# Max-aggregation edge loop: lane and place constants moved into spare PSUM columns, one-hot rewritten as a two-tensor compare, and gather indices copied four groups at a time

A Trainium2 kernel in raw Bass, reviewed for correctness before it was run.

## The reference

~~~python
import numpy as np
import jax
import jax.numpy as jnp
def _softmax(x, axis=-1):
    return jax.nn.softmax(x, axis=axis)
def _gelu(x):
    return jax.nn.gelu(x, approximate=True)
def _silu(x):
    return jax.nn.silu(x)
def _sigmoid(x):
    return jax.nn.sigmoid(x)
def _layernorm(x, axis=-1, eps=1e-05):
    m = jnp.mean(x, axis=axis, keepdims=True)
    v = jnp.var(x, axis=axis, keepdims=True)
    return (x - m) / jnp.sqrt(v + eps)
def _scatter_add(tgt, idx, src, axis=0):
    return tgt.at[idx].add(src)
def _segment_sum(src, seg, n):
    return jax.ops.segment_sum(src, seg, n)
kernel_name = 'mk_gnn_preln_d2_gnn_r8_c8a63d'
def setup_inputs(seed: int=0):
    np.random.seed(seed)
    _w = jnp.asarray
    def _rec_inputs():
        import jax
        import jax.numpy as jnp
        _gk = jax.random.key(seed)
        x = -0.0003713 + 1 * jax.random.normal(jax.random.fold_in(_gk, 1), (12500, 128), jnp.float32)
        src = jax.random.randint(jax.random.fold_in(_gk, 2), (400000,), 0, 12500, jnp.int32)
        dst = jnp.minimum((12500 * jax.random.uniform(jax.random.fold_in(_gk, 3), (400000,)) ** 2.0).astype(jnp.int32), 99999)
        _o = jnp.argsort(dst, stable=True)
        src = src[_o]
        dst = dst[_o]
        edge_type_8 = jax.random.randint(jax.random.fold_in(_gk, 12), (400000,), 0, 8, jnp.int32)
        edge_weight = jax.random.uniform(jax.random.fold_in(_gk, 13), (400000,), jnp.float32, 0.0, 1)
        return (x, src, dst, edge_type_8, edge_weight)
    x, src, dst, edge_type_8, edge_weight = _rec_inputs()
    def _L0_gnn_setup():
        import jax, jax.numpy as jnp
        import numpy as np
        N = 12500
        E = 100000
        D = 128
        key = jax.random.key(seed)
        ks = jax.random.split(key, 12)
        s = lambda fan_in: 1.0 / np.sqrt(fan_in)
        return {'h': jax.random.normal(ks[0], (N, D), dtype=jnp.float32), 'w': jax.random.uniform(ks[1], (E,), dtype=jnp.float32), 'src': jax.random.randint(ks[2], (E,), 0, N, dtype=jnp.int32), 'dst': jax.random.randint(ks[3], (E,), 0, N, dtype=jnp.int32), 'W1': jax.random.uniform(ks[4], (2 * D + 1, D), jnp.float32, -s(2 * D + 1), s(2 * D + 1)), 'b1': jnp.zeros((D,), jnp.float32), 'W2': jax.random.uniform(ks[5], (D, D), jnp.float32, -s(D), s(D)), 'b2': jnp.zeros((D,), jnp.float32), 'U1': jax.random.uniform(ks[6], (2 * D, D), jnp.float32, -s(2 * D), s(2 * D)), 'c1': jnp.zeros((D,), jnp.float32), 'U2': jax.random.uniform(ks[7], (D, D), jnp.float32, -s(D), s(D)), 'c2': jnp.zeros((D,), jnp.float32)}
    _L0_gnn_all = _L0_gnn_setup()
    _L0_gnn_in = {k: v for k, v in _L0_gnn_all.items() if k in ('W1', 'b1', 'W2', 'b2', 'U1', 'c1', 'U2', 'c2')}
    del _L0_gnn_all
    def _L1_gnn_setup():
        import jax, jax.numpy as jnp
        import numpy as np
        N_NODES = 12500
        N_EDGES = 75000
        IN_FEAT = 128
        OUT_FEAT = 128
        NUM_RELS = 8
        NUM_BASES = 4
        key = jax.random.key(seed)
        ks = jax.random.split(key, 8)
        h = jax.random.normal(ks[0], (N_NODES, IN_FEAT), dtype=jnp.float32)
        weight = jax.random.normal(ks[1], (NUM_BASES, IN_FEAT, OUT_FEAT), dtype=jnp.float32) * (1.0 / np.sqrt(IN_FEAT))
        w_comp = jax.random.normal(ks[2], (NUM_RELS, NUM_BASES), dtype=jnp.float32) * (1.0 / np.sqrt(NUM_BASES))
        root_weight = jax.random.normal(ks[3], (IN_FEAT, OUT_FEAT), dtype=jnp.float32) * (1.0 / np.sqrt(IN_FEAT))
        bias = jnp.zeros((OUT_FEAT,), dtype=jnp.float32)
        src = jax.random.randint(ks[4], (N_EDGES,), 0, N_NODES, dtype=jnp.int32)
        dst = jax.random.randint(ks[5], (N_EDGES,), 0, N_NODES, dtype=jnp.int32)
        rel_type = jax.random.randint(ks[6], (N_EDGES,), 0, NUM_RELS, dtype=jnp.int32)
        return {'h': h, 'weight': weight, 'w_comp': w_comp, 'root_weight': root_weight, 'bias': bias, 'src': src, 'dst': dst, 'rel_type': rel_type}
    _L1_gnn_all = _L1_gnn_setup()
    _L1_gnn_in = {k: v for k, v in _L1_gnn_all.items() if k in ('weight', 'w_comp', 'root_weight', 'bias')}
    del _L1_gnn_all
    return {'x': x, 'src': src, 'dst': dst, 'edge_type_8': edge_type_8, 'edge_weight': edge_weight, 'L0_gnn_W1': _L0_gnn_in['W1'], 'L0_gnn_b1': _L0_gnn_in['b1'], 'L0_gnn_W2': _L0_gnn_in['W2'], 'L0_gnn_b2': _L0_gnn_in['b2'], 'L0_gnn_U1': _L0_gnn_in['U1'], 'L0_gnn_c1': _L0_gnn_in['c1'], 'L0_gnn_U2': _L0_gnn_in['U2'], 'L0_gnn_c2': _L0_gnn_in['c2'], 'L1_gnn_weight': _L1_gnn_in['weight'], 'L1_gnn_w_comp': _L1_gnn_in['w_comp'], 'L1_gnn_root_weight': _L1_gnn_in['root_weight'], 'L1_gnn_bias': _L1_gnn_in['bias']}
def reference(x, src, dst, edge_type_8, edge_weight, L0_gnn_W1, L0_gnn_b1, L0_gnn_W2, L0_gnn_b2, L0_gnn_U1, L0_gnn_c1, L0_gnn_U2, L0_gnn_c2, L1_gnn_weight, L1_gnn_w_comp, L1_gnn_root_weight, L1_gnn_bias):
    import jax
    import jax.numpy as jnp
    def _L0_gnn_ref(h, w, src, dst, W1, b1, W2, b2, U1, c1, U2, c2):
        import jax, jax.numpy as jnp
        import numpy as np
        N = 12500
        E = 100000
        D = 128
        n = h.shape[0]
        msg_in = jnp.concatenate([h[src], h[dst], w[:, None]], axis=1)
        msg = jax.nn.relu(msg_in @ W1 + b1) @ W2 + b2
        agg = jax.ops.segment_max(msg, dst, num_segments=n)
        deg = jax.ops.segment_sum(jnp.ones((dst.shape[0],), jnp.int32), dst, num_segments=n)
        agg = jnp.where((deg > 0)[:, None], agg, jnp.zeros((), h.dtype))
        upd_in = jnp.concatenate([h, agg], axis=1)
        return jax.nn.relu(upd_in @ U1 + c1) @ U2 + c2
    def _L1_gnn_ref(h, weight, w_comp, root_weight, bias, src, dst, rel_type):
        import jax, jax.numpy as jnp
        import numpy as np
        N_NODES = 12500
        N_EDGES = 75000
        IN_FEAT = 128
        OUT_FEAT = 128
        NUM_RELS = 8
        NUM_BASES = 4
        B, I, O = weight.shape
        R = w_comp.shape[0]
        W = (w_comp @ weight.reshape(B, I * O)).reshape(R, I, O)
        proj = jnp.einsum('ni,rio->nro', h, W)
        msg = proj[src, rel_type]
        agg = jax.ops.segment_sum(msg, dst, num_segments=h.shape[0])
        out = h @ root_weight + agg + bias
        return jax.nn.relu(out)
    h = jnp.maximum(_layernorm(x, axis=-1), 0.0)
    x = x + _L0_gnn_ref(h, edge_weight, src, dst, L0_gnn_W1, L0_gnn_b1, L0_gnn_W2, L0_gnn_b2, L0_gnn_U1, L0_gnn_c1, L0_gnn_U2, L0_gnn_c2)
    h = jnp.maximum(_layernorm(x, axis=-1), 0.0)
    x = x + _L1_gnn_ref(h, L1_gnn_weight, L1_gnn_w_comp, L1_gnn_root_weight, L1_gnn_bias, src, dst, edge_type_8)
    return x
_drawn_inputs = setup_inputs
def setup_inputs(seed=0):
    import zlib
    import numpy as np
    out = dict(_drawn_inputs(seed))
    spreads = {'L0_gnn_b1': (0.0, 0.8),
     'L0_gnn_b2': (0.0, 0.413),
     'L0_gnn_c1': (0.0, 0.1),
     'L0_gnn_c2': (0.0, 0.1),
     'L1_gnn_bias': (0.0, 0.539)}
    factors = {'edge_weight': 130.328, 'L0_gnn_W1': 3.807}
    for name, (base, spread) in spreads.items():
        noise = np.random.default_rng([zlib.crc32(name.encode()), seed]).standard_normal(out[name].shape)
        drawn = base * np.exp(spread * noise) if base else spread * noise
        out[name] = jnp.asarray(drawn.astype(out[name].dtype))
    for name, factor in factors.items():
        out[name] = (out[name] * factor).astype(out[name].dtype)
    return out
~~~

## The kernel before

This version passed the check below.

Parts that the change does not touch are left out, as marked.

~~~python
import concourse.bass as bass
from concourse import mybir
from contextlib import ExitStack
P = 128
GT = 4
GE = GT * P
GPI = 8
TPI = GT * GPI
AHEAD = 5
HOT = 2
LOGW = 6
W = 1 << LOGW
GPL = 16
LEAD = 8
QUAD = 4
def after(eng, sem, n):
    if not (isinstance(n, int) and n <= 0):
        eng.wait_ge(sem, n)
def there(k):
    return not (isinstance(k, int) and k < 0)
def gnn(nc, x, dst, first, last, src_cols, dst_cols, next_cols, type_cols, w, W1, b1, W2, b2, U1, c1, U2, c2,
        basis, comp_t, root, bias, out, n_real):
    fp32, bf16, i32 = mybir.dt.float32, mybir.dt.bfloat16, mybir.dt.int32
    ALU, ACT, AX = mybir.AluOpType, mybir.ActivationFunctionType, mybir.AxisListType
    RMAX = bass.bass_isa.ReduceOp.max
    NP, D = x.shape
    NT = NP // P
    ET = src_cols.shape[1]
    EP = ET * P
    ITERS = ET // TPI
    NGRP = ITERS * GPI
    NB, _, _ = basis.shape
    NR = comp_t.shape[1]
    CH = 7
    NCH = NT // CH
    CW = CH * P
    CA = 4 * P
    MP = 112
    MG = NGRP // MP
    HALF = 2 * GE
    EPS = 1e-5
    LOW = 3.0e38
    FAR = 2.0 ** 20
    assert NT % (2 * CH) == 0 and 7 * MG * GE // 2 <= NP and NGRP % MP == 0 and D == P and ITERS >= 3 and NCH >= 8
    p_tab = nc.dram_tensor("p_tab", (NP, D), fp32).ap()
    q_tab = nc.dram_tensor("q_tab", (NP + W, D), fp32).ap()
    h2_tab = nc.dram_tensor("h2_tab", (NP, D), fp32).ap()
    marks = nc.dram_tensor("marks", (2, EP), bf16).ap()
    relc_tab = nc.dram_tensor("relc_tab", (P, ET), bf16).ap()
# ... lines 50 to 55 left out
    def sem(name):
        return ctx.enter_context(nc.semaphore(name))
    def tensors(stack, tag=""):
        def sb(name, shape, dt):
            return stack.enter_context(nc.sbuf_tensor(name + tag, shape, dt))
        def ps(name, shape):
            return stack.enter_context(nc.psum_tensor(name + tag, shape, fp32))
# ... lines 63 to 86 left out
    def marks_memory(work):
        n = MG * GE
        dI, pI = work[:, 0:n].bitcast(i32), work[:, n:2 * n].bitcast(i32)
        b16 = work[:, 2 * n:2 * n + 3 * n // 2].bitcast(bf16)
# ... lines 91 to 109 left out
    def marks_vector(dve, m, ext, wide=False):
        dI, pI, cont, lowm, relb = (v[0:MP, :] for v in m)
        g3 = lambda v: v.rearrange("p (g e) -> p g e", e=GE)
        base = g3(dI)[:, :, 0:1].to_broadcast([MP, MG, GE])
        dve.wait_ge(dst_loaded, 16)
        dve.wait_ge(prev_loaded, 16)
        nc.vector.tensor_tensor(cont, dI, pI, ALU.is_equal).then_inc(mark_step, 1)
        dve.wait_ge(mark_step, 1)
        nc.vector.tensor_scalar(lowm, cont, -1.0, LOW, ALU.add, ALU.mult).then_inc(mark_step, 1)
# ... lines 119 to 121 left out
        if wide:
            dve.wait_ge(mark_step, 2)
            last = g3(dI)[:, :, GE - 1:GE].to_broadcast([MP, MG, GE])
            nc.vector.tensor_tensor(g3(cont), g3(dI), last, ALU.not_equal).then_inc(wide_step, 1)
            dve.wait_ge(wide_step, 1)
            nc.vector.tensor_scalar(cont, cont, FAR, W - 0.5, ALU.mult, ALU.add).then_inc(wide_step, 1)
            dve.wait_ge(wide_step, 2)
            dve.wait_ge(mark_step, 3)
            nc.vector.tensor_tensor(relb, relb, cont, ALU.min).then_inc(mark_step, 1)
        span = pI.bitcast(fp32)
        dve.wait_ge(mark_step, 2)
# ... lines 133 to 139 left out
    def marks_vector_places(dve, m, base_b, relc):
# ... lines 141 to 147 left out
        nc.vector.scalar_tensor_tensor(out=g3(relc), in0=g3(dcol), scalar=shift[:, 0:1],
                                       in1=base_b[:, :].unsqueeze(2).to_broadcast([P, NGRP, GT]),
                                       op0=ALU.add, op1=ALU.subtract).then_inc(cols_step, 1)
    def marks_vector_lasts(dve, m, relc, relL):
# ... lines 152 to 154 left out
        dve.wait_ge(cols_step, 3)
        nc.vector.tensor_scalar(relL[:, :], relL[:, :], -1.0, None, ALU.add).then_inc(cols_step, 1)
        dve.wait_ge(cols_step, 4)
    with ctx:
# ... lines 159 to 187 left out
        with ExitStack() as ph:
# ... lines 189 to 235 left out
            with nc.Block() as block:
                @block.sync
                def _(sp):
                    marks_sync(sp, m, base_b)
                    sp.dma_start(xa[:, :, :], x_rows).then_inc(x_loaded, 16)
                    sp.dma_start(w1ab[:, :, :], W1[0:2 * D, :].rearrange("(a p) d -> p a d", a=2)).then_inc(w1_loaded, 16)
                    sp.dma_start(idx0[:, :], src_cols).then_inc(idx_loaded, 16)
                    sp.dma_start(win[:, :], row(first)).then_inc(win_loaded, 16)
                    marks_sync_store(sp, m)
                    def step(i, u):
                        k = 2 * i + u
                        sp.wait_ge(pq_copied_a, k + 1)
                        sp.wait_ge(pq_copied_b, k + 1)
                        sp.dma_start(p_rows[:, bass.ds(k * CH, CH), :], pq[:, u, :, 0, :]).then_inc(p_stored[u], 16)
                        sp.dma_start(q_rows[:, bass.ds(k * CH, CH), :], pq[:, u, :, 1, :]).then_inc(q_stored[u], 16)
                    pairs(sp, step)
                    sp.wait_ge(pad_zeroed, 1)
# ... lines 253 to 260 left out
                @block.gpsimd
                def _(pool):
                    pool.memset(ident[:, :], 0.0).then_inc(ident_zeroed, 1)
                    pool.wait_ge(ident_zeroed, 1)
                    pool.affine_select(out=ident[:, :], in_=ident[:, :], compare_op=ALU.not_equal, fill=1.0,
                                       base=0, pattern=[[-1, P]], channel_multiplier=1).then_inc(ident_ready, 1)
                    pool.iota(lane[:, :], pattern=[[1, W]], base=0, channel_multiplier=0,
                              allow_small_or_imprecise_dtypes=True)
                    pool.iota(pidx[:, :], pattern=[[0, 1]], base=0, channel_multiplier=1,
                              allow_small_or_imprecise_dtypes=True)
                    pool.memset(shift[:, :], 0.0).then_inc(shift_set, 1)
                    pool.memset(zrow[:, :], 0.0).then_inc(pad_zeroed, 1)
                    pool.wait_ge(extent_ready, 2)
                    pool.partition_all_reduce(exta[:, :], ext[:, :], P, RMAX).then_inc(extent_joined, 1)
                @block.scalar
                def _(act):
# ... lines 277 to 284 left out
                    def relu(k):
                        act.wait_ge(h_transposed, k + 1)
                        after(act, pq_done, k)
                        nc.scalar.activation(hs[:, :], psH[:, 0:CW], ACT.Relu).then_inc(h_relu, 1)
                        nc.scalar.activation(hT[:, bass.ds(k * CW, CW)], psH[:, 0:CW], ACT.Relu).then_inc(h_kept, 1)
                    def copy_pq(k, u, n):
                        act.wait_ge(pq_done, k + 1)
# ... lines 292 to 296 left out
                    def step(i, u):
                        k = 2 * i + u
                        deviation(k, u)
                        if not (isinstance(k, int) and k + 1 >= NCH):
                            square(k + 1, 1 - u)
                        if there(k - 1):
# ... lines 303 to 307 left out
                def _(pe):
                    pe.wait_ge(ident_ready, 1)
                    pe.wait_ge(w1_loaded, 16)
                    def step(i, u):
# ... lines 312 to 320 left out
                        for t in range(CH):
                            ins = nc.tensor.matmul(psQ[:, t * 2 * D:(t + 1) * 2 * D], hs[:, t * P:(t + 1) * P],
                                                   w1ab[:, :, :].rearrange("p a d -> p (a d)"), start=True, stop=True)
                        ins.then_inc(pq_done, 1)
                    pairs(pe, step)
                @block.vector
                def _(dve):
# ... lines 328 to 331 left out
                    def center(k, u):
                        xc = xa[:, bass.ds(k * CH, CH), :]
                        nc.vector.tensor_reduce(xsum[:, u, :], xc, AX.X, ALU.add).then_inc(xsum_done, 1)
                        dve.wait_ge(xsum_done, k + 1)
                        if there(k - 2):
                            dve.wait_ge(h_transposed, k - 1)
                        nc.vector.scalar_tensor_tensor(out=hn[:, u, :, :], in0=xsum[:, u, :].unsqueeze(2).to_broadcast([P, CH, D]),
                                                       scalar=-1.0 / D, in1=xc, op0=ALU.mult, op1=ALU.add).then_inc(centered, 1)
                    def scale(k, u):
                        dve.wait_ge(std_done, k + 1)
                        nc.vector.reciprocal(rstd[:, u, :], std[:, u, :]).then_inc(rstd_done, 1)
                        dve.wait_ge(rstd_done, k + 1)
                        nc.vector.tensor_tensor(hn[:, u, :, :], hn[:, u, :, :], rstd[:, u, :].unsqueeze(2).to_broadcast([P, CH, D]),
                                                ALU.mult).then_inc(normed, 1)
                    def variance(k, u):
# ... lines 347 to 356 left out
                    def step(i, u):
                        k = 2 * i + u
                        variance(k, u)
                        if not (isinstance(k, int) and k + 1 >= NCH):
                            dve.nop(nofuse=True)
                            center(k + 1, 1 - u)
                        scale(k, u)
                        if there(k - 1):
                            copy_pq(k - 1, 1 - u, i - 1 + u)
                        if isinstance(k, int) and k == 1:
                            marks_vector_places(dve, m, base_b, relc[:, :])
                        if isinstance(k, int) and k == NCH - 2:
                            marks_vector_lasts(dve, m, relc[:, :], relL)
                    pairs(dve, step)
# ... lines 371 to 373 left out
                    dve.wait_ge(pass_step, 1)
                    nc.vector.tensor_scalar(extI[:, 1:2], extI[:, 0:1], LOGW, None, ALU.logical_shift_right).then_inc(pass_step, 1)
                    dve.wait_ge(pass_step, 2)
                    nc.vector.tensor_scalar(npass[0:1, 0:1], extI[0:1, 1:2], 1.0, None, ALU.add).then_inc(pass_step, 1)
                    dve.wait_ge(pass_step, 3)
        consts_loaded = sem("consts_loaded")
        w1c_loaded = sem("w1c_loaded")
        agg_zeroed = sem("agg_zeroed")
        idx_ready = sem("idx_ready")
        gathered = [sem(f"gathered{n}") for n in range(GPI)]
        qwin_loaded = [sem(f"qwin_loaded{n}") for n in range(GPI)]
        places_loaded = [sem(f"places_loaded{n}") for n in range(GPI // 2)]
        masks_loaded = [sem(f"masks_loaded{n}") for n in range(GPI // 2)]
        wgt_loaded = [sem(f"wgt_loaded{n}") for n in range(GPI // 2)]
        onehot_ready = sem("onehot_ready")
        z_done = sem("z_done")
        relu_done = sem("relu_done")
        msg_done = sem("msg_done")
        scanned = sem("scanned")
        back_done = sem("back_done")
        picks_ready = sem("picks_ready")
        picked = sem("picked")
        added = sem("added")
        tail_loaded = sem("tail_loaded")
        place_ready = sem("place_ready")
        edge_sems = [tail_loaded, place_ready, consts_loaded, w1c_loaded, agg_zeroed, idx_ready, *gathered, *qwin_loaded, *places_loaded,
                     *masks_loaded, *wgt_loaded, onehot_ready, z_done, relu_done, msg_done, scanned, back_done,
                     picks_ready, picked, added]
        def clear(sems):
            with nc.Block() as block:
                @block.gpsimd
                def _(pool):
                    pool.dma_reset()
                    for s in sems:
                        pool.sem_clear(s)
        def max_edges(tag, again, wide=False):
            WQ = W + wide
            with ExitStack() as ph:
                sb, ps = tensors(ph, tag)
                G = sb("G", [P, GPI, GT, D], fp32)
                Qw = sb("Qw", [WQ + 1, GPI, D], fp32)
                oh = sb("oh", [WQ + 1, GPI, GE], fp32)
                Z = sb("Z", [P, 2, GE], fp32)
                R = sb("R", [P, 2, GE], fp32)
                O = sb("O", [P, 2, GE], fp32)
                E = sb("E", [P, 2, GT, W], fp32)
                pl = sb("pl", [WQ, GPI // 2, HALF], bf16)
                mk = sb("mk", [P, GPI // 2, HALF], bf16)
                idxs = sb("idxs", [P, GPI, GT], i32)
                w2 = sb("w2", [P, D], fp32)
                b1c = sb("b1c", [P, 1], fp32)
                b2b = sb("b2b", [P, D], fp32)
                place = sb("place", [P, 1], fp32)
                if wide:
                    tail = sb("tail", [1, NGRP], i32)
                psZ = ps("psZ", [P, 2, GE])
                psM = ps("psM", [P, 2, GE])
                psB = ps("psB", [P, 2, GE])
                psE = ps("psE", [P, 2, GE])
                with nc.Block() as block:
                    @block.sync
                    def _(sp):
                        for s in range(GPI):
                            sp.dma_start(Qw[WQ:WQ + 1, s, :], W1[2 * D:2 * D + 1, :]).then_inc(w1c_loaded, 16)
                        sp.dma_start(w2[:, :], W2).then_inc(consts_loaded, 16)
                        sp.dma_start(b1c[:, :], col(b1)).then_inc(consts_loaded, 16)
                        sp.dma_start(b2b[:, :], b2.partition_broadcast(P)).then_inc(consts_loaded, 16)
                        if wide:
                            sp.dma_start(tail[:, :], row(last)).then_inc(tail_loaded, 16)
                            sp.wait_ge(tail_loaded, 16)
                        def step(i, s):
                            k = GPI * i + s
                            if there(k - GPI):
                                sp.wait_ge(z_done, k - GPI + 1 + (s % 2 == 0))
                            sp.nop(nofuse=True)
                            r0 = sp.value_load(win[0:1, bass.ds(k, 1)], min_val=0, max_val=NP)
                            sp.dma_start(Qw[0:W, s, :], q_tab[bass.ds(r0, W), :]).then_inc(qwin_loaded[s], 16)
                            if wide:
                                r1 = sp.value_load(tail[0:1, bass.ds(k, 1)], min_val=0, max_val=NP)
                                sp.dma_start(Qw[W:WQ, s, :], q_tab[bass.ds(r1, 1), :]).then_inc(qwin_loaded[s], 16)
                            if s % 2 == 0:
                                h = s // 2
                                sp.dma_start(oh[WQ:WQ + 1, s:s + 2, :].rearrange("p a e -> p (a e)"),
                                             row(w)[:, bass.ds(k * GE, HALF)]).then_inc(wgt_loaded[h], 16)
                                if there(k - GPI):
                                    sp.wait_ge(scanned, k - GPI + 3)
                                    sp.nop(nofuse=True)
                                sp.dma_start(pl[:, h, :], marks[0, bass.ds(k * GE, HALF)].partition_broadcast(WQ)
                                             ).then_inc(places_loaded[h], 16)
                                sp.dma_start(mk[:, h, :], marks[1, bass.ds(k * GE, HALF)].partition_broadcast(P)
                                             ).then_inc(masks_loaded[h], 16)
                        sweep(sp, step)
                    @block.gpsimd
                    def _(pool):
                        def step(i, s):
                            k = GPI * i + s
                            pool.wait_ge(idx_ready, k + 1)
                            pool.nop(nofuse=True)
                            if there(k - GPI):
                                pool.wait_ge(z_done, k - GPI + 1)
                                pool.nop(nofuse=True)
                            for j in range(GT):
                                pool.indirect_dma_start(G[:, s, j, :], None, p_tab,
                                                        bass.IndirectOffsetOnAxis(ap=idxs[:, s, j:j + 1], axis=0)
                                                        ).then_inc(gathered[s], 16)
                        sweep(pool, step)
                    @block.tensor
                    def _(pe):
                        pe.wait_ge(consts_loaded, 48)
                        pe.wait_ge(w1c_loaded, 16 * GPI)
                        def z(i, s):
                            k, b = GPI * i + s, s % 2
                            if there(k - 2):
                                pe.wait_ge(relu_done, k - 1)
                            pe.wait_ge(gathered[s], 16 * GT * (i + 1))
                            for j in range(GT):
                                nc.tensor.matmul(psZ[:, b, j * P:(j + 1) * P], G[:, s, j, :], ident[:, :], is_transpose=True,
                                                 start=j == 0, stop=False)
                            pe.wait_ge(onehot_ready, k + 1)
                            pe.wait_ge(wgt_loaded[s // 2], 16 * (i + 1))
                            pe.wait_ge(qwin_loaded[s], (16 + 16 * wide) * (i + 1))
                            nc.tensor.matmul(psZ[:, b, :], Qw[:, s, :], oh[:, s, :], start=False, stop=True).then_inc(z_done, 1)
                        def msg(k, b):
                            pe.wait_ge(relu_done, k + 1)
                            if there(k - 2):
                                pe.wait_ge(scanned, k)
                            nc.tensor.matmul(psM[:, b, :], w2[:, :], Z[:, b, :], start=True, stop=True).then_inc(msg_done, 1)
                        def back(k, b):
                            pe.wait_ge(scanned, k + 2)
                            if there(k - 2):
                                pe.wait_ge(picks_ready, k - 1)
# ... lines 505 to 507 left out
                        def pick(k, b):
                            pe.wait_ge(picks_ready, k + 1)
                            if there(k - 2):
                                pe.wait_ge(added, k - 1)
                            for j in range(GT):
                                ins = nc.tensor.matmul(psE[:, b, 0:W], O[:, b, j * P:(j + 1) * P], E[:, b, j, :],
                                                       start=j == 0, stop=j == GT - 1)
                            ins.then_inc(picked, 1)
                        def step(i, s):
                            k = GPI * i + s
                            z(i, s)
                            if there(k - 1):
                                msg(k - 1, (s + 1) % 2)
                            if there(k - 2):
                                back(k - 2, s % 2)
                            if there(k - 3):
                                pick(k - 3, (s + 1) % 2)
                        sweep(pe, step)
                        msg(NGRP - 1, 1)
                        back(NGRP - 2, 0)
                        pick(NGRP - 3, 1)
                        back(NGRP - 1, 1)
                        pick(NGRP - 2, 0)
                        pick(NGRP - 1, 1)
                    @block.scalar
                    def _(act):
                        act.wait_ge(consts_loaded, 48)
                        def step(i, s):
                            k, b = GPI * i + s, s % 2
                            act.wait_ge(z_done, k + 1)
                            if there(k - 2):
                                act.wait_ge(msg_done, k - 1)
                            nc.scalar.activation(Z[:, b, :], psZ[:, b, :], ACT.Relu, bias=b1c[:, 0:1]).then_inc(relu_done, 1)
                        sweep(act, step)
                    @block.vector
                    def _(dve):
                        nc.vector.tensor_scalar(place[:, :], pidx[:, :], W - 0.5, None, ALU.min).then_inc(place_ready, 1)
                        nc.vector.memset(R[:, 1, :], 0.0).then_inc(scanned, 1)
                        def indices(i, s):
                            k = GPI * i + s
                            if there(k - GPI):
                                dve.wait_ge(gathered[s], 16 * GT * i)
                            nc.vector.tensor_copy(idxs[:, s, :], idx0[:, bass.ds(k * GT, GT)]).then_inc(idx_ready, 1)
                        def onehot(i, s):
                            k, b = GPI * i + s, s % 2
                            if there(k - GPI):
                                dve.wait_ge(z_done, k - GPI + 1)
                            dve.wait_ge(places_loaded[s // 2], 16 * (i + 1))
                            nc.vector.tensor_scalar(oh[0:WQ, s, :], pl[:, s // 2, b * GE:(b + 1) * GE], place[0:WQ, 0:1], None,
                                                    ALU.is_equal).then_inc(onehot_ready, 1)
                        def scan(i, s):
                            k, b = GPI * i + s, s % 2
                            dve.wait_ge(masks_loaded[s // 2], 16 * (i + 1))
                            dve.wait_ge(msg_done, k + 1)
                            dve.wait_ge(scanned, k + 1)
                            if there(k - 2):
                                dve.wait_ge(back_done, k - 1)
                            nc.vector.tensor_tensor_scan(R[:, b, :], mk[:, s // 2, b * GE:(b + 1) * GE], psM[:, b, :],
                                                         R[:, 1 - b, GE - 1:GE], ALU.add, ALU.max).then_inc(scanned, 1)
                        def picks(k, b):
                            dve.wait_ge(back_done, k + 1)
                            if there(k - 2):
                                dve.wait_ge(picked, k - 1)
                            nc.vector.tensor_tensor(O[:, b, :].rearrange("p (j d) -> p j d", j=GT),
                                                    psB[:, b, :].rearrange("p (j d) -> p j d", j=GT),
                                                    b2b[:, :].unsqueeze(1).to_broadcast([P, GT, D]), ALU.add)
                            nc.vector.tensor_tensor(E[:, b, :, :], lane[:, :].unsqueeze(1).to_broadcast([P, GT, W]),
                                                    relL[:, bass.ds(k * GT, GT)].unsqueeze(2).to_broadcast([P, GT, W]),
                                                    ALU.is_equal).then_inc(picks_ready, 1)
                        def add(k, b):
                            dve.wait_ge(picked, k + 1)
                            after(dve, added, k)
                            dve.nop(nofuse=True)
                            r0 = dve.value_load(win[0:1, bass.ds(k, 1)], min_val=0, max_val=NP)
                            to = aggT[:, bass.ds(r0, W)]
                            nc.vector.tensor_tensor(to, psE[:, b, 0:W], to, ALU.add).then_inc(added, 1)
                        for s in range(AHEAD):
                            indices(0, s)
                        if not again:
                            nc.vector.memset(aggT[:, 0:NP + W], 0.0).then_inc(agg_zeroed, 1)
                        dve.wait_ge(place_ready, 1)
                        for s in range(HOT):
                            onehot(0, s)
                        dve.wait_ge(consts_loaded, 48)
                        if not again:
                            dve.wait_ge(agg_zeroed, 1)
                        def step(i, s):
                            k = GPI * i + s
                            if not (isinstance(k, int) and k + HOT >= NGRP):
                                onehot(i + (s + HOT) // GPI, (s + HOT) % GPI)
                            if not (isinstance(k, int) and k + AHEAD >= NGRP):
                                indices(i + (s + AHEAD) // GPI, (s + AHEAD) % GPI)
                            if there(k - 1):
                                scan(i - (s == 0), (s + GPI - 1) % GPI)
                            if there(k - 2):
                                picks(k - 2, s % 2)
                            if there(k - 3):
                                add(k - 3, (s + 1) % 2)
                        sweep(dve, step)
                        scan(ITERS - 1, GPI - 1)
                        picks(NGRP - 2, 0)
                        add(NGRP - 3, 1)
                        picks(NGRP - 1, 1)
                        add(NGRP - 2, 0)
                        add(NGRP - 1, 1)
        win_moved = sem("win_moved")
        def move_windows(tag, relL=None, wide=False):
            with ExitStack() as ph:
                sb, _ = tensors(ph, tag)
                if relL is None:
                    spare = hT
                    relL = sb("relLm", [P, ET], bf16)
                else:
                    spare = sb("spare", [P, 7 * MG * GE // 2], fp32)
                relc = sb("relcm", [P, ET], bf16)
                base_b = sb("basem", [P, NGRP], i32)
                ext = sb("extm", [P, 1], fp32)
                m = marks_memory(spare[:, :])
                with nc.Block() as block:
                    @block.sync
                    def _(sp):
                        marks_sync(sp, m, base_b)
                        marks_sync_store(sp, m, wide)
                        marks_sync_end(sp, relc[:, :])
                    @block.vector
                    def _(dve):
                        step = 0 if wide else W
                        nc.vector.tensor_scalar(win[0:1, :], win[0:1, :], float(step), float(NP), ALU.add, ALU.min).then_inc(win_moved, 1)
                        nc.vector.tensor_scalar(shift[:, :], shift[:, :], -float(step), None, ALU.add).then_inc(shift_set, 1)
                        nc.vector.memset(ext[:, :], 0.0).then_inc(extent_ready, 1)
                        marks_vector(dve, m, ext, wide)
                        marks_vector_places(dve, m, base_b, relc[:, :])
                        marks_vector_lasts(dve, m, relc[:, :], relL)
        def enter():
            for eng in (nc.sync, nc.gpsimd, nc.tensor, nc.scalar, nc.vector):
                eng.nop(nofuse=True)
        def passes():
            return nc.values_load(npass[0:1, 0:1], min_val=1, max_val=NP // W + 1)
        max_edges("", False)
        more = passes()
        with nc.If(more > 1):
            enter()
            clear(mark_sems + edge_sems)
            move_windows("_w", relL, True)
            max_edges("_w", False, True)
            with nc.Fori(1, more):
                clear(mark_sems + edge_sems)
                move_windows("_a", relL)
                max_edges("_a", True)
        nc.end_ifs()
        estack.close()
        xkeep, _ = tensors(ctx)
        xa = xkeep("xa", [P, NT, D], fp32)
        with ExitStack() as ph:
# ... lines 662 to 706 left out
            with nc.Block() as block:
                @block.sync
                def _(sp):
# ... lines 710 to 713 left out
                    def step(i, u):
                        k = 2 * i + u
                        sp.wait_ge(h2_rowed, k + 1)
                        sp.dma_start(h2_rows[:, bass.ds(k * CH, CH), :],
                                     hr2[:, u, :].rearrange("p (t d) -> p t d", t=CH)).then_inc(h2_stored[u], 16)
                    pairs(sp, step)
# ... lines 720 to 722 left out
                def _(pe):
                    pe.wait_ge(wts_loaded, 16 * len(loads))
                    def first_layer(k):
                        after(pe, y1_relu, k)
                        for a, n in ((0, CA), (CA, CW - CA)):
                            nc.tensor.matmul(psY[:, a:a + n], u1[:, 0, :], hT[:, bass.ds(k * CW + a, n)], start=True, stop=False)
                            ins = nc.tensor.matmul(psY[:, a:a + n], u1[:, 1, :], aggT[:, bass.ds(k * CW + a, n)], start=False, stop=True)
                        ins.then_inc(y1_done, 1)
                    def second_layer(k):
                        pe.wait_ge(y1_relu, k + 1)
                        after(pe, x1_added, k)
                        for t in range(CH):
                            ins = nc.tensor.matmul(psX[:, t * P:(t + 1) * P], y1[:, t * P:(t + 1) * P], u2[:, :],
                                                   start=True, stop=True)
                        ins.then_inc(y2_done, 1)
                    def turn(k, u):
# ... lines 739 to 809 left out
                def _(dve):
# ... lines 811 to 814 left out
                    def update(k, u):
# ... lines 816 to 818 left out
                        dve.wait_ge(x1_added, k + 1)
                        nc.vector.tensor_tensor(xc, xc, c2b[:, :].unsqueeze(1).to_broadcast([P, CH, D]), ALU.add).then_inc(x1_done, 1)
                        dve.wait_ge(x1_done, k + 1)
                        dve.nop(nofuse=True)
# ... lines 823 to 863 left out
        def sum_edges(tag):
            with ExitStack() as ph:
# ... lines 866 to 868 left out
                G = hT[:, 0:GPL * GT * D].rearrange("p (s j d) -> p s j d", s=GPL, j=GT)
# ... lines 870 to 879 left out
                V = sb("V", [P, NB, D], fp32)
# ... lines 881 to 886 left out
                S = sb("S", [P, 2, GT, NB, W], fp32)
                A = sb("A", [P, 2, NB, W], fp32)
# ... lines 889 to 891 left out
                with nc.Block() as block:
# ... lines 893 to 899 left out
                    @block.gpsimd
                    def _(pool):
                        pool.iota(rel_no[:, :], pattern=[[1, NR]], base=0, channel_multiplier=0,
                                  allow_small_or_imprecise_dtypes=True).then_inc(l1_iota, 1)
                        def step(i, s):
                            k = GPL * i + s
                            if s % QUAD == 0:
                                pool.wait_ge(l1_idx_ready, (GPL // QUAD) * i + s // QUAD + 1)
                                pool.nop(nofuse=True)
                            if there(k - GPL):
                                pool.wait_ge(summed, k - GPL + 1)
                                pool.nop(nofuse=True)
                            for j in range(GT):
# ... lines 913 to 955 left out
                    def _(dve):
                        dve.wait_ge(l1_consts, 16 * (NB + 3))
                        dve.wait_ge(l1_iota, 1)
                        def indices(i, s):
                            k = GPL * i + s
                            if there(k - GPL):
# ... lines 962 to 964 left out
                            nc.vector.tensor_copy(idxs[:, s:s + QUAD, :].rearrange("p s j -> p (s j)"),
                                                  idx0[:, bass.ds(k * GT, QUAD * GT)]).then_inc(l1_idx_ready, 1)
                        def coefs(n):
                            dve.nop(nofuse=True)
                            nc.vector.tensor_tensor(thot[:, :, :], typ[:, bass.ds(n * TPI, TPI)].unsqueeze(2).to_broadcast([P, TPI, NR]),
                                                    rel_no[:, :].unsqueeze(1).to_broadcast([P, TPI, NR]),
                                                    ALU.is_equal).then_inc(types_hot, 1)
                            dve.wait_ge(types_hot, n + 1)
                            for b in range(NB):
# ... lines 974 to 978 left out
                        def select(i, s):
                            k, b = GPL * i + s, s % 2
                            nc.vector.tensor_tensor(hot[:, b, :, :], lane[:, :].unsqueeze(1).to_broadcast([P, GT, W]),
                                                    relc[:, bass.ds(k * GT, GT)].unsqueeze(2).to_broadcast([P, GT, W]),
                                                    ALU.is_equal).then_inc(hot_ready, 1)
                            dve.wait_ge(hot_ready, k + 1)
                            dve.wait_ge(coef_step, 2 * (2 * i + s // GPI) + 2)
# ... lines 986 to 1014 left out
        with nc.If(more > 1):
            enter()
            clear(mark_sems)
            with nc.Block() as block:
# ... lines 1019 to 1022 left out
                def _(dve):
                    dve.wait_ge(win_reset, 16)
                    nc.vector.tensor_scalar(win[0:1, :], win[0:1, :], -float(W), None, ALU.add).then_inc(win_moved, 1)
                    nc.vector.memset(shift[:, :], float(W)).then_inc(win_moved, 1)
            move_windows("_b")
# ... lines 1028 to 1037 left out
        with ExitStack() as ph:
# ... lines 1039 to 1045 left out
            with nc.Block() as block:
                @block.scalar
                def _(act):
                    def step(i, u):
                        k = 2 * i + u
                        if there(k - 2):
                            act.wait_ge(ra_transposed, k - 1)
                        nc.scalar.activation(ra[:, u, :], aggT[:, bass.ds(k * CW, CW)], ACT.Relu).then_inc(ra_done, 1)
                    pairs(act, step)
                @block.tensor
# ... lines 1056 to 1074 left out
                def _(sp):
                    def step(i, u):
                        k = 2 * i + u
                        sp.wait_ge(x2_done, k + 1)
                        sp.dma_start(out_rows[:, bass.ds(k * CH, CH), :], xa[:, bass.ds(k * CH, CH), :]).then_inc(out_stored, 16)
                    pairs(sp, step)
                    sp.wait_ge(out_stored, 16 * NCH)
_INS = ['x', 'dst', 'first', 'last', 'src_cols', 'dst_cols', 'next_cols', 'type_cols', 'w', 'W1', 'b1', 'W2', 'b2', 'U1', 'c1',
        'U2', 'c2', 'basis', 'comp_t', 'root', 'bias']
def kernel(x, src, dst, edge_type_8, edge_weight, L0_gnn_W1, L0_gnn_b1, L0_gnn_W2, L0_gnn_b2, L0_gnn_U1, L0_gnn_c1,
# ... lines 1085 to 1109 left out
    for name in _INS:
        a = np.ascontiguousarray(ins[name])
        arrays[f"in_{name}"] = a
        args.append(nc.dram_tensor(f"in_{name}", a.shape, mybir.dt.from_np(a.dtype), kind="ExternalInput").ap())
    args.append(nc.dram_tensor("out_x", (n_pad, d), mybir.dt.float32, kind="ExternalOutput").ap())
# ... lines 1115 to 1118 left out
~~~

## The change

The change cuts Vector-engine work in the max-aggregation sweep and keeps its repeated comparisons from taking two SBUF inputs. The lane ramp and the clamped partition number are written once into unused columns of `psE`, so the one-hot and pick-matrix compares take one operand from PSUM and one from SBUF. Gather indices are copied in half-rounds of four groups instead of one group per step. This replaces eight small copies and eight Pool waits per iteration with two of each.

~~~diff
--- before.py
+++ after.py
@@ -5,9 +5,8 @@
 GT = 4
 GE = GT * P
 GPI = 8
 TPI = GT * GPI
-AHEAD = 5
 HOT = 2
 LOGW = 6
 W = 1 << LOGW
 GPL = 16
@@ -422,15 +421,17 @@
                 idxs = sb("idxs", [P, GPI, GT], i32)
                 w2 = sb("w2", [P, D], fp32)
                 b1c = sb("b1c", [P, 1], fp32)
                 b2b = sb("b2b", [P, D], fp32)
-                place = sb("place", [P, 1], fp32)
                 if wide:
                     tail = sb("tail", [1, NGRP], i32)
                 psZ = ps("psZ", [P, 2, GE])
                 psM = ps("psM", [P, 2, GE])
                 psB = ps("psB", [P, 2, GE])
                 psE = ps("psE", [P, 2, GE])
+                laneP = psE[:, 0, W:2 * W]
+                place = psE[:, 0, 2 * W:2 * W + 1]
+                HALVES = GPI // 2
                 with nc.Block() as block:
                     @block.sync
                     def _(sp):
                         for s in range(GPI):
@@ -466,10 +467,11 @@
                     @block.gpsimd
                     def _(pool):
                         def step(i, s):
                             k = GPI * i + s
-                            pool.wait_ge(idx_ready, k + 1)
-                            pool.nop(nofuse=True)
+                            if s % HALVES == 0:
+                                pool.wait_ge(idx_ready, 2 * i + s // HALVES + 1)
+                                pool.nop(nofuse=True)
                             if there(k - GPI):
                                 pool.wait_ge(z_done, k - GPI + 1)
                                 pool.nop(nofuse=True)
                             for j in range(GT):
@@ -540,22 +542,26 @@
                             nc.scalar.activation(Z[:, b, :], psZ[:, b, :], ACT.Relu, bias=b1c[:, 0:1]).then_inc(relu_done, 1)
                         sweep(act, step)
                     @block.vector
                     def _(dve):
-                        nc.vector.tensor_scalar(place[:, :], pidx[:, :], W - 0.5, None, ALU.min).then_inc(place_ready, 1)
+                        nc.vector.tensor_scalar(place, pidx[:, :], W - 0.5, None, ALU.min).then_inc(place_ready, 1)
+                        nc.vector.tensor_copy(laneP, lane[:, :]).then_inc(place_ready, 1)
                         nc.vector.memset(R[:, 1, :], 0.0).then_inc(scanned, 1)
                         def indices(i, s):
                             k = GPI * i + s
                             if there(k - GPI):
-                                dve.wait_ge(gathered[s], 16 * GT * i)
-                            nc.vector.tensor_copy(idxs[:, s, :], idx0[:, bass.ds(k * GT, GT)]).then_inc(idx_ready, 1)
+                                for n in range(s, s + HALVES):
+                                    dve.wait_ge(gathered[n], 16 * GT * i)
+                            dve.nop(nofuse=True)
+                            nc.vector.tensor_copy(idxs[:, s:s + HALVES, :].rearrange("p s j -> p (s j)"),
+                                                  idx0[:, bass.ds(k * GT, HALVES * GT)]).then_inc(idx_ready, 1)
                         def onehot(i, s):
                             k, b = GPI * i + s, s % 2
                             if there(k - GPI):
                                 dve.wait_ge(z_done, k - GPI + 1)
                             dve.wait_ge(places_loaded[s // 2], 16 * (i + 1))
-                            nc.vector.tensor_scalar(oh[0:WQ, s, :], pl[:, s // 2, b * GE:(b + 1) * GE], place[0:WQ, 0:1], None,
-                                                    ALU.is_equal).then_inc(onehot_ready, 1)
+                            nc.vector.tensor_tensor(oh[0:WQ, s, :], place[0:WQ, 0:1].to_broadcast([WQ, GE]),
+                                                    pl[:, s // 2, b * GE:(b + 1) * GE], ALU.is_equal).then_inc(onehot_ready, 1)
                         def scan(i, s):
                             k, b = GPI * i + s, s % 2
                             dve.wait_ge(masks_loaded[s // 2], 16 * (i + 1))
                             dve.wait_ge(msg_done, k + 1)
@@ -570,9 +576,9 @@
                                 dve.wait_ge(picked, k - 1)
                             nc.vector.tensor_tensor(O[:, b, :].rearrange("p (j d) -> p j d", j=GT),
                                                     psB[:, b, :].rearrange("p (j d) -> p j d", j=GT),
                                                     b2b[:, :].unsqueeze(1).to_broadcast([P, GT, D]), ALU.add)
-                            nc.vector.tensor_tensor(E[:, b, :, :], lane[:, :].unsqueeze(1).to_broadcast([P, GT, W]),
+                            nc.vector.tensor_tensor(E[:, b, :, :], laneP.unsqueeze(1).to_broadcast([P, GT, W]),
                                                     relL[:, bass.ds(k * GT, GT)].unsqueeze(2).to_broadcast([P, GT, W]),
                                                     ALU.is_equal).then_inc(picks_ready, 1)
                         def add(k, b):
                             dve.wait_ge(picked, k + 1)
@@ -580,13 +586,12 @@
                             dve.nop(nofuse=True)
                             r0 = dve.value_load(win[0:1, bass.ds(k, 1)], min_val=0, max_val=NP)
                             to = aggT[:, bass.ds(r0, W)]
                             nc.vector.tensor_tensor(to, psE[:, b, 0:W], to, ALU.add).then_inc(added, 1)
-                        for s in range(AHEAD):
-                            indices(0, s)
+                        indices(0, 0)
                         if not again:
                             nc.vector.memset(aggT[:, 0:NP + W], 0.0).then_inc(agg_zeroed, 1)
-                        dve.wait_ge(place_ready, 1)
+                        dve.wait_ge(place_ready, 2)
                         for s in range(HOT):
                             onehot(0, s)
                         dve.wait_ge(consts_loaded, 48)
                         if not again:
@@ -594,12 +599,12 @@
                         def step(i, s):
                             k = GPI * i + s
                             if not (isinstance(k, int) and k + HOT >= NGRP):
                                 onehot(i + (s + HOT) // GPI, (s + HOT) % GPI)
-                            if not (isinstance(k, int) and k + AHEAD >= NGRP):
-                                indices(i + (s + AHEAD) // GPI, (s + AHEAD) % GPI)
                             if there(k - 1):
                                 scan(i - (s == 0), (s + GPI - 1) % GPI)
+                            if s % HALVES == 0 and not (isinstance(k, int) and k + HALVES >= NGRP):
+                                indices(i + s // HALVES, HALVES - s)
                             if there(k - 2):
                                 picks(k - 2, s % 2)
                             if there(k - 3):
                                 add(k - 3, (s + 1) % 2)
~~~

## The check

The check is the build for the chip, then a run in the instruction-level simulator with its race detector on. The run must end, and the outputs must be finite and agree with the reference within bounds. The ways it can end:

A. it passes
B. a data race: two accesses to the same memory (SBUF, PSUM or DRAM) that nothing orders, a PSUM bank conflict among them
C. a semaphore race: a wait that different increments can meet, or an increment or clear that is not ordered with a wait and can change what the wait sees
D. deadlock or hang: instructions wait on each other for ever, whether the build finds the cycle, the simulator stops, or the run times out
E. NaN or inf turns up in an output or on the way
F. wrong values: finite, but they differ from the reference by more than the check allows
G. a read of memory that was never written or still holds another tile's data, or an access out of bounds
H. the build refuses the kernel: no space, an operand or instruction that the hardware rules do not allow, or a check of the builder such as low-precision accumulation
I. the chip stops the program with an error

## The review, before the run

**Index batching.** `indices(0, 0)` makes `idx_ready` 1. Step (i,0) issues `indices(i, 4)` and raises it to 2i+2. Step (i,4) issues `indices(i+1, 0)` and raises it to 2i+3.
- Pool waits for `2 * i + s // HALVES + 1`, which is 2i+1 at s=0 and 2i+2 at s=4. These match on every trip.
- The last refill is skipped because k = NGRP-4 gives k+HALVES = NGRP.
- Slots s with `s % HALVES != 0` are covered by the earlier Pool wait in program order.

**Reuse of `idxs`.** `indices(i+1, 0)` waits for `gathered[0..3]` >= 64(i+1), so iteration i's gathers into those slots have finished reading. `scan(8i+3)` runs just before and already implies z(8i+3), so this cannot deadlock. `indices(i, 4)` likewise follows scan(8i-1). No later gather can raise those semaphores early, because it needs the new `idx_ready`.

**Initialisation.** `place` and `laneP` are written fully by DVE, each with an increment. `dve.wait_ge(place_ready, 2)` precedes every reader. `place_ready` is in `edge_sems`, so later passes start from zero.

**Operand rules and values.**
- PSUM writes are fp32, and each compare has only one PSUM input.
- `place` is 63.5 at partition 64 for the wide pass, as before.
- Swapping the operands of `is_equal` changes nothing.
- `start=j == 0` in `pick` clears written-bits, not bytes. The kernel already reads `psX` and `psQ` columns after a later `start=True` in the same bank, so the constants survive.

**PSUM banks: the place that deserves the least trust.** `psZ`, `psM`, `psB` and `psE` each hold two 512-float banks, so all eight banks are taken. `laneP` is `psE[:, 0, W:2 * W]` and `place` is column 2W of the same slice. Both share bank 0 with `psE[:, 0, 0:W]`, which TensorE writes in `pick` for every even group. The bytes are disjoint but the bank and all four quadrants are the same. The Trainium skill, "PSUM — Partial Sum Buffer", requires semaphores by bank and quadrant, and says different columns still collide.

Take m odd. DVE `picks(m)` waits for `back_done` >= m+1 and `picked` >= m-1, so picks 0..m-2 are finished. The previous `add(m-2)` also covers only pick(m-2).

PE runs `back(m)` and then `pick(m-1)` in one step. `pick(m-1)` waits for `picks_ready` >= m and `added` >= m-2, and neither depends on `picks(m)`. So the completion of `back(m)` releases `picks(m)` on DVE while PE goes straight on to `pick(m-1)`. That pick writes bank 0 (m-1 is even) while the `E` compare may read `laneP` from bank 0.

With m=3: DVE has `back_done`=4 and `picked`=2, and pick(2) into bank 0 needs only `picks_ready`=3 and `added`=1. Nothing orders the two.

The one-hot has the same hole. In DVE step k, `onehot(k+2)` reads `place` after `add(k-4)`, which implies pick(k-4) only. `pick(k-3)` can already be running, and for odd k it writes bank 0. The wait `z_done` >= k-5 does not help.

For even m there is no conflict. pick(m-1) goes to bank 1, pick(m) waits for picks(m), and pick(m-2) is covered by `picked`.

The old code had no such overlap, because `lane` and `place` were in SBUF. Its `psE` ping-pong was closed by `picked` and `added` per bank. A detector that compares only bytes would let the new version through, which is the main way it could pass.

**Other suspicions.** Waits are monotone and each new semaphore total has one producer engine. SBUF use falls slightly. `AHEAD` has no remaining use in the code shown.

Chances: A 0.25, B 0.65, C 0.01, D 0.02, E 0.01, F 0.01, G 0.01, H 0.03, I 0.01

Forecast: B

## The result

The version failed with a data race.

~~~text
PsumBankConflict: PSUM bank conflict (core 0): PE WRITE(psE) and the earlier DVE READ(psE) both use PSUM bank 6, partitions 0-31, and nothing orders them: the earlier instruction is DVE instruction #115 and engine PE is only synchronized with DVE instructions through #114. Two engines may not access one 2048-byte PSUM bank within the same 32-partition quadrant at the same time, reads included and whether or not their bytes overlap (here partitions 0-63 on DVE and 0-127 on PE): the bank is one single-ported RAM per partition and the hardware does not arbitrate. On trn2 the NEFF runs to completion and NRT reports TRAINIUM_NC_ERROR_TYPE_PSUM_COLLISION (NRT_EXEC_COMPLETED_WITH_ERR, code 1004), a colliding read can return corrupted data and a colliding Activation or DVE write is mostly dropped; measured for every pairing of a PE write, an Activation read or write and a DVE read or write in one block, clean across quadrants and across banks. Order the two with a semaphore wait, or put them on different banks. (neuron-cc's scheduler fences such pairs, in a pass concourse does not run; Tile serializes the accesses to each PSUM bank.)
Prior Instruction I-2234 : DVE TensorTensor wait:S[places_loaded2]>=16 out=[dt.float32@oh_set+2560:[[4096, 64], [1, 512]]] in=[dt.float32@psE_set+128:[[1024, 64], [0, 512]], dt.bfloat16@pl_set+2560:[[4096, 64], [1, 512]]] op=AluOpType.is_equal  update:S[onehot_ready]++1
Current Instruction I-1524 :  PE Matmult wait:S[picks_ready]>=1 out=[dt.float32@psE_set:[[1024, 128], [1, 64]]] in=[dt.float32@E_set:[[512, 128], [1, 64]], dt.float32@O_set:[[1024, 128], [1, 128]]] start_tensor_calc=True stop_tensor_calc=False tile_size=(128, 128) tile_position=(0, 0) 
~~~

## The repair

A later version passed the same check. Against the failing version:

~~~diff
--- before.py
+++ after.py
@@ -421,21 +421,22 @@
                 idxs = sb("idxs", [P, GPI, GT], i32)
                 w2 = sb("w2", [P, D], fp32)
                 b1c = sb("b1c", [P, 1], fp32)
                 b2b = sb("b2b", [P, D], fp32)
                 if wide:
                     tail = sb("tail", [1, NGRP], i32)
                 psZ = ps("psZ", [P, 2, GE])
                 psM = ps("psM", [P, 2, GE])
                 psB = ps("psB", [P, 2, GE])
-                psE = ps("psE", [P, 2, GE])
-                laneP = psE[:, 0, W:2 * W]
-                place = psE[:, 0, 2 * W:2 * W + 1]
+                psE = ps("psE", [P, GE])
+                psC = ps("psC", [P, GE])
+                laneP = psC[:, 0:W]
+                place = psC[:, W:W + 1]
                 HALVES = GPI // 2
                 with nc.Block() as block:
                     @block.sync
                     def _(sp):
                         for s in range(GPI):
                             sp.dma_start(Qw[WQ:WQ + 1, s, :], W1[2 * D:2 * D + 1, :]).then_inc(w1c_loaded, 16)
                         sp.dma_start(w2[:, :], W2).then_inc(consts_loaded, 16)
                         sp.dma_start(b1c[:, :], col(b1)).then_inc(consts_loaded, 16)
                         sp.dma_start(b2b[:, :], b2.partition_broadcast(P)).then_inc(consts_loaded, 16)
@@ -503,22 +504,21 @@
                         def back(k, b):
                             pe.wait_ge(scanned, k + 2)
                             if there(k - 2):
                                 pe.wait_ge(picks_ready, k - 1)
                             for j in range(GT):
                                 ins = nc.tensor.transpose(psB[:, b, j * P:(j + 1) * P], R[:, b, j * P:(j + 1) * P], ident[:, :])
                             ins.then_inc(back_done, 1)
                         def pick(k, b):
                             pe.wait_ge(picks_ready, k + 1)
-                            if there(k - 2):
-                                pe.wait_ge(added, k - 1)
+                            after(pe, added, k)
                             for j in range(GT):
-                                ins = nc.tensor.matmul(psE[:, b, 0:W], O[:, b, j * P:(j + 1) * P], E[:, b, j, :],
+                                ins = nc.tensor.matmul(psE[:, 0:W], O[:, b, j * P:(j + 1) * P], E[:, b, j, :],
                                                        start=j == 0, stop=j == GT - 1)
                             ins.then_inc(picked, 1)
                         def step(i, s):
                             k = GPI * i + s
                             z(i, s)
                             if there(k - 1):
                                 msg(k - 1, (s + 1) % 2)
                             if there(k - 2):
                                 back(k - 2, s % 2)
@@ -580,19 +580,19 @@
                             nc.vector.tensor_tensor(E[:, b, :, :], laneP.unsqueeze(1).to_broadcast([P, GT, W]),
                                                     relL[:, bass.ds(k * GT, GT)].unsqueeze(2).to_broadcast([P, GT, W]),
                                                     ALU.is_equal).then_inc(picks_ready, 1)
                         def add(k, b):
                             dve.wait_ge(picked, k + 1)
                             after(dve, added, k)
                             dve.nop(nofuse=True)
                             r0 = dve.value_load(win[0:1, bass.ds(k, 1)], min_val=0, max_val=NP)
                             to = aggT[:, bass.ds(r0, W)]
-                            nc.vector.tensor_tensor(to, psE[:, b, 0:W], to, ALU.add).then_inc(added, 1)
+                            nc.vector.tensor_tensor(to, psE[:, 0:W], to, ALU.add).then_inc(added, 1)
                         indices(0, 0)
                         if not again:
                             nc.vector.memset(aggT[:, 0:NP + W], 0.0).then_inc(agg_zeroed, 1)
                         dve.wait_ge(place_ready, 2)
                         for s in range(HOT):
                             onehot(0, s)
                         dve.wait_ge(consts_loaded, 48)
                         if not again:
                             dve.wait_ge(agg_zeroed, 1)
~~~

## Which parts matter

Each of these was run through the same check:

- only the part of the repair at lines 430 to 432 (from `psE = ps("psE", [P, 2, GE])`) of the failing version: was refused by the build ("IndexError: too many indices for AP: access pattern is 2-dimensional, but 3 were indexed /   line 528, in _: sweep(pe, step) /   line 80, in sweep: step(0, s)")
- only the part of the repair at lines 512 to 515 (from `if there(k - 2):`) of the failing version: was refused by the build ("IndexError: slice (Some(0), Some(64), None) for dimension 1 is out of range [0, 2] for [128, 2, 512] /   line 526, in _: sweep(pe, step) /   line 80, in sweep: step(0, s)")
- only the part of the repair at lines 589 to 589 (from `nc.vector.tensor_tensor(to, psE[:, b, 0:W], to, ALU.add).then_inc(adde`) of the failing version: was refused by the build ("IndexError: slice (Some(0), Some(64), None) for dimension 1 is out of range [0, 2] for [128, 2, 512] /   line 611, in _: sweep(dve, step) /   line 80, in sweep: step(0, s)")
- the repair without its part at lines 430 to 432 (from `psE = ps("psE", [P, 2, GE])`) of the failing version: was refused by the build ("IndexError: slice (Some(0), Some(64), None) for dimension 1 is out of range [0, 2] for [128, 2, 512] /   line 526, in _: sweep(pe, step) /   line 80, in sweep: step(0, s)")
- the repair without its part at lines 512 to 515 (from `if there(k - 2):`) of the failing version: was refused by the build ("IndexError: too many indices for AP: access pattern is 2-dimensional, but 3 were indexed /   line 528, in _: sweep(pe, step) /   line 80, in sweep: step(0, s)")
- the repair without its part at lines 589 to 589 (from `nc.vector.tensor_tensor(to, psE[:, b, 0:W], to, ALU.add).then_inc(adde`) of the failing version: was refused by the build ("IndexError: too many indices for AP: access pattern is 2-dimensional, but 3 were indexed /   line 611, in _: sweep(dve, step) /   line 80, in sweep: step(0, s)")

## Why

The fault is in two lines that place constants inside a bank TensorE writes:

`laneP = psE[:, 0, W:2 * W]`
`place = psE[:, 0, 2 * W:2 * W + 1]`

`psE` is `[P, 2, GE]` fp32, two banks of 512 columns. Both constants are in its first bank, beside columns 0 to 63, which `pick` writes for every even group. `psZ`, `psM` and `psB` take six banks, which fits the message's bank 6 for `psE[:, 0]`. The bytes are disjoint, but bank and quadrants are shared.

The `psE` protocol was made for one DVE reader, `add`. `picked` and `added` order `pick` against `add` for each of the two banks. They leave some writes by `pick` unordered with the new readers, the one-hot and the `E` compare.

The instructions in the message can be counted out:
- The DVE read writes `oh` at offset 2560 = 5 × 512 and reads `pl` at 2560 = 2 × 1024 + 512, so it is `onehot(0, 5)`. Its `psE` operand at offset 128 = 2W is `place`. DVE issues it first in `step(0, 3)`, because `HOT` is 2. Group 5 is below `GPI`, so it has no `z_done` wait, only `places_loaded2` >= 16.
- The PE write waits for `picks_ready` >= 1 and uses offset 0 of `O`, `E` and `psE`. That is the first matmul of `pick(0, 0)`, at the end of PE `step(0, 3)`. It has no `added` wait, since `there(-2)` is false.

DVE `step(0, 2)` ends with the `E` compare of `picks(0, 0)`, because `there(k - 3)` is still false. `onehot(0, 5)` is the next DVE instruction. PE's other DVE waits in that step are older: `onehot_ready` >= 4 comes from `onehot(0, 3)`, and `scanned` >= 3 from `scan(0, 1)`. PE is therefore ordered through the `E` compare, which fits "only synchronized with DVE instructions through #114", and `onehot(0, 5)` is #115.

By the same counting, the `E` compare of `picks(1, 1)` is unordered with `pick(0, 0)`, and the pattern returns for later odd groups. The run stopped at the first conflict, so this second pair is not shown by a run.

The repair makes `psE` one bank and adds `psC`, one bank for the constants: `laneP = psC[:, 0:W]` and `place = psC[:, W:W + 1]`. The total stays at eight banks. In this sweep only DVE touches `psC`, so neither compare can meet a PE write there. This is a real cure; the accesses are on different RAMs.

The other hunks pay for the bank taken from `psE`. With one bank, `pick(k)` must wait until `add(k-1)` has read it, hence `after(pe, added, k)` in place of `added` >= k-1. That cannot lock: `pick(k)` already waits for `picks(k)`, the next DVE work in the step is `add(k-1)`, and of PE's work that waits only for `pick(k-1)`. The operands in `pick` and `add` become `psE[:, 0:W]` to match the new shape.

The runs of parts do not separate these roles. All six were refused by the build with index errors, because the hunks share the shape of `psE`. They show only that the hunks must go together. That the old `added` count with a single bank would race is reasoning, not run. Keeping `lane` and `place` in SBUF with the rest of the change is a smaller repair in banks, also not run.

The index batching and its `idx_ready` counts are unchanged by the repair and have nothing to do with the fault.

## On a chip

It would also do harm on a chip whenever the two accesses overlap in time: the Trainium skill's page "PSUM — Partial Sum Buffer" says a TensorE write and a VectorE read in one bank and quadrant collide even at disjoint columns, ending the run with status 1004. A colliding read mostly returns wrong data, here of `place` or the lane ramp, which could spoil the one-hot or the pick matrix. How often the overlap would occur on hardware is not shown.

## The review in hindsight

The review chose B and was right. The deciding step was to treat `psE` as banks and quadrants instead of columns ("The bytes are disjoint but the bank and all four quadrants are the same"), and then to list what each new reader in bank 0 had waited for.

Its one-hot sentence is the reported pair: "`pick(k-3)` can already be running, and for odd k it writes bank 0." With k=3 that is `onehot(0, 5)` against `pick(0, 0)`.

Its example was right but could have been closer to the first conflict. It led with the `E` compare and worked m=3, where `pick(2)` is the writer. Its own formula already holds at m=1, against `pick(0, 0)`, and DVE issues `onehot(0, 5)` before `picks(1, 1)` in the same step. Putting k=3 into the one-hot line would have named the exact first conflict.

## What to carry to other kernels

When data moves into spare columns of a PSUM tensor, list every engine that touches that bank and quadrant, and find a wait for each cross-engine pair; disjoint columns do not help. A handshake built for one reader, such as `picked` and `added` for `add`, need not cover a second reader placed in the same bank. When the constants get their own bank and a ping-pong buffer shrinks from two banks to one to pay for it, tighten the producer's wait by one trip in the same edit, and check that the tighter wait cannot deadlock.
